# A change to a kernel

A Trainium2 kernel in Tile. Each change is traced through the code before it is run; then its result is given, and at the end why.

## The inputs

The reference program's inputs, by name, type and shape:

~~~text
L0_attn_hidden_states: float32 [8, 256, 128]
L0_attn_Wq: float32 [256, 128]
L0_attn_Wk: float32 [256, 128]
L0_attn_Wv: float32 [1024, 128]
L0_attn_Wo: float32 [128, 1024]
L0_attn_g_weight: float32 [64]
L0_ffn_gate_w: float32 [2, 128]
L0_ffn_w1: float32 [2, 128, 512]
L0_ffn_b1: float32 [2, 512]
L0_ffn_w2: float32 [2, 512, 128]
L0_ffn_b2: float32 [2, 128]
L0_ffn_sw1: float32 [128, 512]
L0_ffn_sb1: float32 [512]
L0_ffn_sw2: float32 [512, 128]
L0_ffn_sb2: float32 [128]
L1_attn_W_qkv: float32 [128, 384]
L1_attn_W_o: float32 [128, 128]
L1_ffn_Wg: float32 [8, 128]
L1_ffn_W1: float32 [8, 256, 128]
L1_ffn_W2: float32 [8, 256, 128]
L1_ffn_W3: float32 [8, 128, 256]
~~~

## The kernel

This version passes the check below. Parts that the changes do not touch are left out, as marked.

~~~python
import math
from contextlib import ExitStack
import numpy as np
import concourse.bass as bass
import concourse.tile as tile
from concourse import mybir
from concourse.masks import make_identity
from concourse._compat import with_exitstack
F32 = mybir.dt.float32
BF16 = mybir.dt.bfloat16
I32 = mybir.dt.int32
AF = mybir.ActivationFunctionType
ALU = mybir.AluOpType
AX = mybir.AxisListType
P = 128
B, T, D = 8, 256, 128
NT = B * T // P
TG = 4
NG = NT // TG
GW = TG * P
NH = 16
FD = 16
HD = 64
DH = 8
HID = 512
E, F = 8, 256
NFC = E * F // P
SN = 2 * TG + E - 1
SW = D + 2
SC = 3 * P
# ... lines 31 to 34 left out
S_GW, S_WG, S_B1, S_G = 0, 2, 10, 22
C_COS, C_SIN, C_M2, C_M4, C_TRI, C_TWO, C_SEL, C_ONE, C_LOW, C_FULL, C_TILE, C_DEST, C_END = 0, 256, 512, 514, 518, 582, 614, 742, 746, 748, 752, 767, 775
# ... lines 37 to 83 left out
):
# ... lines 85 to 87 left out
    cpool = ctx.enter_context(tc.tile_pool(name="const", bufs=1))
    xpool = ctx.enter_context(tc.tile_pool(name="x", bufs=6))
    gpool = ctx.enter_context(tc.tile_pool(name="group", bufs=2))
    hpool = ctx.enter_context(tc.tile_pool(name="hidden", bufs=4))
    spool = ctx.enter_context(tc.tile_pool(name="stat", bufs=4))
# ... lines 93 to 95 left out
    wpool = layer0.enter_context(tc.tile_pool(name="work", bufs=3))
    lpool = layer0.enter_context(tc.tile_pool(name="layer0", bufs=2))
# ... lines 98 to 102 left out
    def bank(name):
        f = turns.pop(0)
        turns.append(f)
        return f(name)
# ... lines 107 to 122 left out
    cst = load(consts, C_END, "cst", nc.gpsimd)
    wv_sb = load(wv, 1024, "wv", nc.scalar, lpool)
    sml = load(small, 23, "sml", nc.gpsimd)
    wo_raw = hpool.tile([P, 8 * D], F32, tag="hid", name="wo_raw")
    nc.scalar.dma_start(wo_raw, wo)
    xs = {0: load_x(0)}
    for g in range(1, NG):
        xts[g] = load_xt(g)
        xs[g] = load_x(g)
    w1_sb = load(w1, 3 * HID, "w1", nc.sync, w0pool)
    w2_sb = load(w2, 3 * HID, "w2", nc.sync, w0pool)
    b2_sb = load(b2, D, "b2", nc.gpsimd)
# ... lines 135 to 137 left out
    ident = cpool.tile([P, P], F32, tag="ident", name="ident")
# ... lines 139 to 142 left out
        t = wpool.tile([P, SC], F32, tag="at", name=name)
# ... lines 144 to 163 left out
    before = cpool.tile([P, P], BF16, tag="before", name="before")
# ... lines 165 to 176 left out
    slots = [
        dram.tile([SN * P, SW], F32, tag=f"slots{g}", name=f"slots{g}") for g in range(NG)
    ]
    answers = [
        dram.tile([2 * GW, D], F32, tag=f"answers{g}", name=f"answers{g}") for g in range(NG)
    ]
    empty = cpool.tile([P, SW], F32, tag="empty", name="empty")
    nc.gpsimd.memset(empty, 0.0)
    nc.gpsimd.memset(empty[:, D + 1 : D + 2], 1e6)
    for t in slots:
        nc.sync.dma_start(
            t.rearrange("(t p) w -> p t w", p=P),
            empty.unsqueeze(1).broadcast_to([P, SN, SW]),
# ... lines 190 to 197 left out
    wo_sb = lpool.tile([P, 8, D], F32, tag="wo", name="wo_sb", bufs=1)
    nc.vector.tensor_scalar_mul(
        wo_sb.rearrange("p c d -> p (c d)"), wo_raw, sml[:, S_G : S_G + 1]
    )
# ... lines 202 to 214 stand in the diff
            nc.tensor.transpose(pt[:, t * P : (t + 1) * P], src[:, t, :], ident)
        if dst is None:
            dst = gpool.tile([P, GW], F32, tag="xT", name=f"xT_{name}")
        if eng is nc.scalar:
            nc.scalar.copy(dst, pt)
        else:
# ... lines 221 to 238 stand in the diff
                mv[:, t, 0:1],
                rs[:, t : t + 1],
                ALU.subtract,
                ALU.mult,
            )
        return y
    SQ_SCALE = 0.25 * math.sqrt(0.5)
    def attention0():
        two = cst[:, C_TWO : C_TWO + 32]
        sel = cst[:, C_SEL : C_SEL + P]
        xsum = spool.tile([P, B], F32, tag="xsum", name="xsum", bufs=1)
        vsum = spool.tile([P, 8, B], F32, tag="vsum", name="vsum", bufs=1)
# ... lines 251 to 256 left out
        def project(g):
            xT = xts[g]
            qTs[g] = lpool.tile([P, 2, GW], F32, tag="qT", name=f"qT_{g}")
            kTs[g] = gpool.tile([P, 4, GW], F32, tag="kT", name=f"kT_{g}")
            vs[g] = [
                hpool.tile([P, 2, NH * HD], F32, tag="hid", name=f"v_{g}_{s}") for s in range(2)
            ]
            def queries(f):
                pq = bank(f"pq_{g}_{f}")
                nc.tensor.matmul(
                    pq, wqk_sb[:, f * P : (f + 1) * P], xT, start=True, stop=True
                )
                nc.scalar.copy(qTs[g][:, f, :], pq)
            def keys(f):
                pk = bank(f"pk_{g}_{f}")
                nc.tensor.matmul(
                    pk, wqk_sb[:, (2 + f) * P : (3 + f) * P], xT, start=True, stop=True
                )
                for j in range(2):
                    nc.vector.tensor_scalar_mul(
                        kTs[g][:, 2 * f + j, :], pk, cst[:, C_M2 + j : C_M2 + j + 1]
                    )
            def values(t, hf):
                pv = bank(f"pv_{g}_{t}_{hf}")
                w = slice(hf * 512, (hf + 1) * 512)
                nc.tensor.matmul(
                    pv, xT[:, t * P : (t + 1) * P], wv_sb[:, w], start=True, stop=True
                )
                nc.scalar.copy(vs[g][t // 2][:, t % 2, w], pv)
            out = []
            for hf in range(2):
                out += [(queries, hf), (keys, hf), (values, 0, hf), (values, 1, hf)]
            out += [(values, t, hf) for hf in range(2) for t in (2, 3)]
            return out
        def sums():
            for g in range(NG):
# ... lines 293 to 310 left out
        def scores(n):
            b, f, j = n // 4, n // 2 % 2, n % 2
            g, c = b // 2, (b % 2) * T
            qT, kT = qTs[g], kTs[g]
            ps = ps_q.tile([P, 4, 512], F32, tag="q", name=f"s_{n}")
# ... lines 316 to 332 left out
            at = wpool.tile([P, 4, SC], F32, tag="at", name=f"at_{n}")
# ... lines 334 to 343 left out
        def attend0(n):
            b, s = n // 4, n % 4
            at, v = ats.pop(n), vs[b // 2][b % 2]
# ... lines 347 to 380 left out
        def norms(b):
# ... lines 382 to 388 left out
            sd = spool.tile([P, 16, 2], F32, tag="sdr", name=f"sdr_{b}")
            nc.scalar.activation(
# ... lines 391 to 393 left out
                bias=eps_rms,
                scale=1.0 / HD,
# ... lines 396 to 398 left out
            rs = lpool.tile([P, 512], F32, tag="rs", name=f"rs_{b}", bufs=1)
            nc.vector.transpose(rs, rt)
            rs0[b] = rs
        def spread(b):
            rows = dram.tile([2, 4, 512], F32, tag="norms", name=f"nr_{b}", bufs=2)
            t = lpool.tile([P, 4, 512], F32, tag="bc", name=f"bc_{b}")
            for j in range(2):
                nc.sync.dma_start(rows[j], rs0[b][j:P:32, :])
            for j in range(2):
                nc.sync.dma_start(
                    t[j * HD : (j + 1) * HD], rows[j : j + 1].broadcast_to([HD, 4, 512])
                )
            for s in range(4):
                rs0[b, s] = t[:, s, :]
        def scaled(b, s):
            if b == B - 1:
                pb = bank(f"pbc_{b}{s}")
                r = slice(32 * s, 32 * s + 32)
                nc.tensor.matmul(pb, sel[r, :], rs0[b][r, :], start=True, stop=True)
            else:
                pb = rs0[b, s]
            yn = ys.pop(4 * b + s)
            nc.vector.tensor_mul(yn, yn, pb)
            ys[b, s] = yn.rearrange("p (c t) -> p c t", c=2)
        def outputs(b, q):
            g, t = b // 2, 2 * (b % 2) + q
            if q == 0:
                pys[b] = bank(f"po_{b}")
# ... lines 427 to 435 left out
            if t == 0:
                rs0["r", g] = gpool.tile([P, TG, D], F32, tag="r", name=f"r0_{g}")
            r = rs0["r", g]
            nc.vector.tensor_add(r[:, t, :], po, xs[g][:, t, :])
            if t == TG - 1:
                xs[g] = layernorm(r, f"a{g}")
        def drain():
            t = [hpool.tile([P, 4, GW], F32, tag="hid", name=f"f0_{i}") for i in range(2)]
            at = {"x0T": t[0][:, 0, :], "x1T": t[0][:, 1, :]}
            ring = [t[0][:, 2, :], t[0][:, 3, :], t[1][:, 0, :], t[1][:, 1, :]]
            used, ps = {"hq": 0, "ps": 0}, []
            def buf(name, _):
                if name in at:
                    return at[name]
                used["hq"] += 1
                return ring[used["hq"] % 4]
            def pbank(_):
                if not ps:
# ... lines 454 to 460 stand in the diff
            f(*a)
        sums()
# ... lines 463 to 474 stand in the diff
            if n == n_steps - 2:
                first0 = drain()
                work += first0[:1]
            if n == n_steps - 1:
                work += first0[1:2]
            if n == n_steps:
                work += first0[2:]
            for b in range(B):
                k = n - 5 - 4 * b
                if k == 0:
                    norms(b)
                    if b < B - 1:
                        spread(b)
                if b < B - 1:
# ... lines 489 to 492 left out
                            scaled(b, s)
                else:
                    if k in (1, 2):
                        scaled(b, 2 * k - 2)
# ... lines 497 to 503 stand in the diff
        def split():
            pd = bank(f"pd_{g}")
            nc.tensor.matmul(pd, gdiff, got["x"], start=True, stop=True)
            got[0] = buf("x0T", g)
            nc.vector.scalar_tensor_tensor(
                got[0], pd, 0.0, got["x"], ALU.is_ge, ALU.mult
            )
            got[1] = buf("x1T", g)
            nc.gpsimd.tensor_sub(got[1], got["x"], got[0])
        def up(n):
            k = (8 + n) % 12
            ph = pbank(f"ph_{g}_{n}")
            nc.tensor.matmul(
                ph,
                w1_sb[:, k * P : (k + 1) * P],
                got[("x", 0, 1)[n // 4]],
                start=True,
                stop=True,
# ... lines 522 to 528 stand in the diff
        def down(n):
            k = (8 + n) % 12
            if n == 0:
                got["o"] = obank(f"pf_{g}")
            nc.tensor.matmul(
                got["o"],
                w2_sb[:, k * P : (k + 1) * P],
                hq.pop(n),
# ... lines 537 to 539 left out
        def back():
            got["y"] = buf("hq", f"{g}_y")
            nc.scalar.activation(got["y"], got["o"], AF.Identity, bias=b2col)
        def ended():
            pt = pbank(f"pb_{g}")
# ... lines 545 to 566 stand in the diff
            [P, GW], F32, tag=name, name=f"{name}_{g}", bufs=3 if name == "hq" else 1
        )
    def o_bank(name):
        return ps_o.tile([P, 512], F32, tag="o", name=name)
# ... lines 571 to 573 left out
        return ps_q.tile([P, 2, 512], F32, tag="q", name=name)[:, 0, :]
    def mid_done():
        nonlocal mpool
        mid_pools.close()
# ... lines 578 to 587 stand in the diff
            lpool.tile([P, 2, P], F32, tag=f"mx{i}", name=f"mx{i}", bufs=1) for i in range(2)
        ]
        for t in maxima:
            nc.gpsimd.memset(t, 0.0)
        vaug = []
        for i in range(2):
            t = lpool.tile([P, TG, NH, 32], F32, tag=f"vaug{i}", name=f"vaug{i}", bufs=1)
            nc.gpsimd.memset(t, 1.0)
            vaug.append(t)
        rows = [slice(32 * i, 32 * i + 32) for i in range(4)]
        def pairs(name):
            return [
                ps_q.tile([P, 2, 512], F32, tag="q", name=f"{name}_{h}") for h in range(2)
            ]
        def inputs(g):
            rot = {}
            def turn():
                rot["x"] = transposed(xs[g], f"b{g}", nc.scalar)
                qT = lpool.tile([P, 2, GW], F32, tag="rq", name=f"rq_{g}")
# ... lines 607 to 613 stand in the diff
                    pq, w[:, n * P : (n + 1) * P], rot["x"], start=True, stop=True
                )
                t = lpool.tile([P, 2, T], F32, tag="part", name=f"part_{g}_{n}{part}")
                nc.vector.scalar_tensor_tensor(
# ... lines 618 to 620 left out
                    cst[:, tab : tab + T].unsqueeze(1).broadcast_to([P, 2, T]),
                    ALU.mult,
                    ALU.mult,
                )
                rot[n, part] = t
                if part == 1:
                    full = lpool.tile([P, GW], F32, tag="rk", name=f"rk_{g}_{n}", bufs=1)
# ... lines 628 to 645 stand in the diff
                    nc.tensor.matmul(
                        pv[:, t * P : (t + 1) * P],
                        rot["x"][:, t * P : (t + 1) * P],
                        wqkv_sb[:, 2 * P : 3 * P],
                        start=True,
                        stop=True,
                    )
                nc.scalar.copy(
# ... lines 654 to 665 stand in the diff
            ps = pairs(f"sa_{b}{part}")
            js = slice(0, 4) if part == 0 else slice(2 * part - 2, 2 * part)
            n_low = (3, 2, 1)[part]
            q = slice(c, c + P) if part == 0 else slice(c + P, c + T)
            k = slice(c, c + P) if part == 0 else slice(c, c + T)
            for i, r in enumerate(rows):
                o = ps[i // 2][:, i % 2, :]
                nc.tensor.matmul(
                    o.rearrange("p (j k) -> p j k", j=js.stop - js.start)[:, :n_low, :],
                    qT[r, 0, q],
                    kT[r, js.start : js.start + n_low, k],
# ... lines 677 to 679 left out
            for i, r in enumerate(rows):
                if part == 1:
                    break
                o = ps[i // 2][:, i % 2, :]
                nc.tensor.matmul(
                    o.rearrange("p (j k) -> p j k", j=js.stop - js.start)[:, n_low, :],
                    qT[r, 1, q],
                    kT[r, 3, k],
# ... lines 688 to 690 left out
            for i in range(4):
                o = ps[i // 2][:, i % 2, :]
# ... lines 693 to 703 left out
            for h in range(2):
                nc.vector.tensor_reduce(
                    mx[:, 2 * h : 2 * h + 2, 3 * js.start : 3 * js.stop - 2 : 3],
                    ps[h].rearrange("p i (j k) -> p i j k", j=js.stop - js.start),
# ... lines 708 to 711 left out
        def turn_maxima(b):
            pt = bank(f"pmx_{b}")
            for q in range(2):
                nc.tensor.transpose(pt[:, q * P : (q + 1) * P], maxima[b % 2][:, q, :], ident)
            qT, c = state[b // 2][0], (b % 2) * T
            qms[b] = lpool.tile([P, 2, T], F32, tag="qm", name=f"qm_{b}")
            for j, rows_free in enumerate((low, high)):
# ... lines 719 to 726 left out
        def weights(b, part):
            kT = state[b // 2][1]
            c = (b % 2) * T
            ps = pairs(f"sb_{b}{part}")
# ... lines 731 to 760 left out
        def attend1(b, j):
# ... lines 762 to 779 left out
            if jj == 1:
                nc.scalar.copy(ysb[b][:, 2 * jp : 2 * jp + 2, :], pa)
        def turned(b, q):
            pt = bank(f"pyt_{b}{q}")
            for j in range(4):
                nc.tensor.transpose(
                    pt[:, j * P : (j + 1) * P], ysb[b][:, j, q * P : (q + 1) * P], ident
                )
            heads = pt.rearrange("p (n r) -> p n r", r=32)
            den = spool.tile([P, NH, 1], F32, tag="den", name=f"den_{b}{q}")
            nc.vector.reciprocal(den, heads[:, :, DH : DH + 1])
            if q == 0:
                aug[b] = lpool.tile([P, 2, D], F32, tag="y1", name=f"y1_{b}")
            nc.vector.tensor_mul(
                aug[b][:, q, :].rearrange("p (n d) -> p n d", d=DH),
                heads[:, :, 0:DH],
                den.broadcast_to([P, NH, DH]),
            )
        def back1(b):
            y = aug.pop(b)
            pt = bank(f"pyu_{b}")
            for q in range(2):
                nc.tensor.transpose(pt[:, q * P : (q + 1) * P], y[:, q, :], ident)
            yTs[b] = lpool.tile([P, T], F32, tag="y1T", name=f"y1T_{b}")
            nc.scalar.copy(yTs[b], pt[:, :T])
        def ended1(b):
            g, s = b // 2, b % 2
            yT = yTs.pop(b)
            po = bank(f"pz_{b}")
# ... lines 809 to 816 left out
            if s == 0:
                rs[g] = gpool.tile([P, TG, D], F32, tag="r", name=f"r2_{g}")
            nc.vector.tensor_add(
                rs[g][:, 2 * s : 2 * s + 2, :],
                po[:, : 2 * P].rearrange("p (q d) -> p q d", q=2),
# ... lines 822 to 845 stand in the diff
                    out=slots[g],
                    out_offset=bass.IndirectOffsetOnAxis(
                        ap=slot_is[g][:, t, r : r + 1], axis=0
                    ),
                    in_=pay[r][:, t, :],
                    in_offset=None,
# ... lines 852 to 872 stand in the diff
            if s == LATE:
                turns.extend([a_bank, q_bank, q_bank])
            if 0 <= b < B:
                if k == 0:
                    turn_maxima(b)
            if k % 2 == 0 and 0 <= b + 1 < B:
                largest(b + 1, k // 2)
            if k % 2 == 1 and 0 <= b < B:
                weights(b, k // 2)
            for f, *a in fixed.pop(s, ()):
# ... lines 883 to 892 stand in the diff
                n = 6
            for _ in range(min(n, len(queue))):
                f, *a = queue.pop(0)
                if f is not None:
                    f(*a)
# ... lines 898 to 911 stand in the diff
                nc.tensor.matmul(
                    pg[:, E * t : E * (t + 1)],
                    got["xT"][:, t * P : (t + 1) * P],
                    sml[:, S_WG : S_WG + E],
# ... lines 916 to 926 stand in the diff
        other = s.unsqueeze(2).broadcast_to(shape)
        own = s.unsqueeze(3).broadcast_to(shape)
        gt = spool.tile(shape, F32, tag="gt", name=f"gt_{g}", bufs=1)
        nc.vector.tensor_tensor(gt, other, own, ALU.is_gt)
        ge = spool.tile(shape, F32, tag="ge", name=f"ge_{g}", bufs=1)
        nc.vector.tensor_tensor(ge, other, own, ALU.is_ge)
        ge_f = ge.rearrange("p t a b -> p t (a b)")
        nc.vector.tensor_mul(
            ge_f,
            ge_f,
            cst[:, C_TRI : C_TRI + E * E].unsqueeze(1).broadcast_to([P, TG, E * E]),
        )
# ... lines 939 to 944 stand in the diff
        ex = spool.tile([P, TG, E], F32, tag="ex", name=f"ex_{g}")
        nc.scalar.activation(ex, s, AF.Exp)
        num = spool.tile([P, TG, E], F32, tag="num", name=f"num_{g}")
        nc.vector.scalar_tensor_tensor(num, rank, 2.0, ex, ALU.is_lt, ALU.mult)
        den = spool.tile([P, TG, 1], F32, tag="gden", name=f"gden_{g}")
        nc.vector.tensor_reduce(den, num, AX.X, ALU.add)
        rec = spool.tile([P, TG, 1], F32, tag="grec", name=f"grec_{g}")
# ... lines 952 to 963 stand in the diff
            nc.vector.tensor_reduce(pay[n][:, :, D : D + 1], w[:, :, n, :], AX.X, ALU.add)
# ... lines 965 to 972 stand in the diff
        nc.tensor.matmul(
            pc[:, : E * (n + 1)],
            before,
            chosen.rearrange("p t e -> p (t e)"),
# ... lines 977 to 979 left out
        for t in range(n):
            nc.tensor.matmul(
                pcv[:, t + 1 :, :],
                ones_bf,
                chosen[:, t : t + 1, :].broadcast_to([P, n - t, E]),
# ... lines 985 to 990 stand in the diff
        nc.vector.tensor_tensor(
            q,
            cnt[:, n, :].unsqueeze(2).broadcast_to([P, E, n]),
            cst[:, C_FULL : C_FULL + n].unsqueeze(1).broadcast_to([P, E, n]),
            ALU.is_gt,
        )
        tiles = spool.tile([P, E], F32, tag="tiles", name=f"tiles_{g}", bufs=1)
        nc.vector.tensor_reduce(tiles, q, AX.X, ALU.add)
        w = spool.tile([P, E, E], F32, tag="cw", name=f"cw_{g}", bufs=1)
        nc.vector.tensor_tensor(
            w,
            tiles.unsqueeze(1).broadcast_to([P, E, E]),
            cst[:, C_TRI : C_TRI + E * E].rearrange("p (a b) -> p a b", a=E),
            ALU.mult,
        )
        base = spool.tile([P, E], F32, tag="base", name=f"base_{g}", bufs=1)
        nc.vector.tensor_reduce(base, w, AX.X, ALU.add)
        place = spool.tile([P, n, E], F32, tag="place", name=f"place_{g}", bufs=1)
        nc.vector.scalar_tensor_tensor(
            place,
            base.unsqueeze(1).broadcast_to([P, n, E]),
            float(P),
            cnt[:, 0:n, :],
            ALU.mult,
            ALU.add,
        )
        pick2 = spool.tile([P, n, 2, E], F32, tag="pick2", name=f"pick2_{g}", bufs=1)
        nc.vector.tensor_tensor(
            pick2, ranked, place.unsqueeze(2).broadcast_to([P, n, 2, E]), ALU.mult
        )
        slot = spool.tile([P, n, 2], F32, tag="slot", name=f"slot_{g}", bufs=1)
        nc.vector.tensor_reduce(slot, pick2, AX.X, ALU.add)
        slot_i = spool.tile([P, n, 2], I32, tag="slot_i", name=f"slot_i_{g}", bufs=2)
        nc.vector.tensor_copy(slot_i, slot)
        nc.vector.tensor_add(base, base, tiles)
        u = spool.tile([P, SN, E], F32, tag="cu", name=f"cu_{g}", bufs=1)
        nc.vector.tensor_tensor(
            u,
            base.unsqueeze(1).broadcast_to([P, SN, E]),
            cst[:, C_TILE : C_TILE + SN].unsqueeze(2).broadcast_to([P, SN, E]),
            ALU.is_le,
        )
        nets = spool.tile([P, SN], F32, tag="nets", name=f"nets_{g}", bufs=1)
        nc.vector.tensor_reduce(nets, u, AX.X, ALU.add)
        nets_i = spool.tile([P, SN], I32, tag="nets_i", name=f"nets_i_{g}", bufs=3)
        nc.vector.tensor_scalar_min(nets_i, nets, float(E - 1))
        return slot_i, nets_i
# ... lines 1038 to 1044 stand in the diff
        def fetch(c):
            k = min(TG, SN - c * TG)
            xg[c] = mpool.tile([P, TG, SW], F32, tag="xg", name=f"xg_{g}{c}", bufs=3)
            nc.sync.dma_start(
                xg[c][:, :k, :],
                slots[g][c * GW : c * GW + k * P, :].rearrange("(t p) w -> p t w", p=P),
            )
        def turn_in(c):
            k = min(TG, SN - c * TG)
            pt = bank(f"px_{g}{c}")
# ... lines 1055 to 1061 stand in the diff
            nc.gpsimd.tensor_copy(di[c][:, :k], xg[c][:, :k, D + 1])
            if c + 2 < n_chunks:
                fetch(c + 2)
        def up(i):
            net[i] = nc.values_load(
                nets_i[0:1, i : i + 1],
# ... lines 1068 to 1070 left out
                skip_runtime_bounds_check_because="a count of at most 8, and no more than 7",
            )
            ph = bank(f"pg_{g}{i}")
            nc.tensor.matmul(
                ph,
                xT[i // TG][:, (i % TG) * P : (i % TG + 1) * P],
                e12_sb[:, bass.ds(net[i], 1), :].rearrange("p e f -> p (e f)"),
# ... lines 1078 to 1098 stand in the diff
            )
        def down(m):
            k = min(2, SN - 2 * m)
            po = bank(f"pd1_{g}{m}")
            yg = mpool.tile([P, 2, D], F32, tag="yg", name=f"yg_{g}{m}", bufs=3)
            for a in range(k):
                i = 2 * m + a
                for c in range(2):
                    nc.tensor.matmul(
                        po[:, a * P : (a + 1) * P],
                        hT[m][:, 2 * a + c, :],
                        e3_sb[:, bass.ds(net[i], 1), c * D : (c + 1) * D].rearrange(
                            "p e d -> p (e d)"
                        ),
                        start=(c == 0),
                        stop=(c == 1),
                    )
            for a in range(k):
# ... lines 1117 to 1123 stand in the diff
                        yg[:, a, :], po[:, a * P : (a + 1) * P], AF.Copy, scale=gt
                    )
                j = nc.gpsimd.indirect_dma_start(
                    out=answers[g],
                    out_offset=bass.IndirectOffsetOnAxis(ap=di[c][:, t : t + 1], axis=0),
                    in_=yg[:, a, :],
                    in_offset=None,
                    bounds_check=2 * GW - 1,
# ... lines 1132 to 1168 stand in the diff
        tc.manual_schedule(engines={mybir.EngineType.PE}),
    ):
        attention0()
    early.close()
    mid_pools = ExitStack()
    route = ctx.enter_context(tc.tile_pool(name="route", bufs=3, reuse_waits="tile"))
    e12_sb = load(e12, 2 * E * F, "e12", nc.sync, route).rearrange("p (e f) -> p e f", e=E)
    e3_sb = load(e3, E * F, "e3", nc.sync, route).rearrange("p (e d) -> p e d", e=E)
    lpool = ctx.enter_context(tc.tile_pool(name="layer1", bufs=2, reuse_waits="tile"))
    midpool = mid_pools.enter_context(tc.tile_pool(name="mid", bufs=1, side="right", reuse_waits="tile"))
    ps_q = ctx.enter_context(tc.tile_pool(name="ps_q", bufs=2, space=bass.MemoryType.PSUM, reuse_waits="tile"))
    ps_a = ctx.enter_context(tc.tile_pool(name="ps_a", bufs=1, space=bass.MemoryType.PSUM, reuse_waits="tile"))
# ... lines 1181 to 1187 stand in the diff
    "x",
    "xt",
    "wqk",
    "wv",
# ... lines 1192 to 1203 left out
def laid_out(i):
# ... lines 1205 to 1213 left out
    return {
        "x": i["L0_attn_hidden_states"].reshape(B * T, D),
        "wqk": np.concatenate([i["L0_attn_Wq"].T, i["L0_attn_Wk"].T], 1),
        "xt": i["L0_attn_hidden_states"].reshape(B * T, D).T,
        "wv": i["L0_attn_Wv"].reshape(NH, HD, D)[HEADS].reshape(NH * HD, D).T,
        "wo": chunks(i["L0_attn_Wo"].T.reshape(NH, HD, D)[HEADS].reshape(NH * HD, D), 8),
# ... lines 1220 to 1230 left out
        "w2": chunks(w2.reshape(12 * P, D), 12),
        "wqkv": np.concatenate([qkv[:, order], qkv[:, 2 * D :]], 1),
        "wsw": qkv[:, order].reshape(D, 2 * NH, 2, DH // 2)[:, :, ::-1].reshape(D, 2 * D),
        "wo1": i["L1_attn_W_o"].reshape(4, 4, DH, D).transpose(1, 0, 2, 3).reshape(D, D),
        "e12": np.concatenate([i["L1_ffn_W1"], i["L1_ffn_W2"]], 1).reshape(2 * E * F, D).T,
        "e3": chunks(i["L1_ffn_W3"].transpose(0, 2, 1).reshape(E * F, D), NFC),
        "consts": shape_constants(),
    }
def kernel(**inputs):
# ... lines 1240 to 1244 left out
    for name in _ORDER:
        a = np.ascontiguousarray(given[name])
        arrays[f"in_{name}"] = a
        args.append(
            nc.dram_tensor(
# ... lines 1250 to 1252 left out
    args.append(nc.dram_tensor("out_0", (B * T, D), F32, kind="ExternalOutput").ap())
# ... lines 1254 to 1257 left out
~~~

## The check

Each version is built for the chip and then run in the instruction-level simulator with its race detector on. The run must end, and the outputs must be finite and agree with the reference within bounds. A version can fail by a data race, a semaphore race, a deadlock, NaN or inf, wrong values, a read of memory that it has not written, or a refusal by the build. The simulator fills memory that was never written with NaN and refuses most reads of bytes that still belong to an earlier tile. Tile gives a tile its slot at its first write; tiles of one tag take their slots in the order in which the code first writes them, while other ready work may be reordered; a deadlock over slots is found when the kernel is built.

## Change 1, to the kernel above

~~~diff
--- before.py
+++ after.py
@@ -202,13 +202,14 @@
     ones3 = cpool.tile([3, 1], F32, tag="ones3", name="ones3")
     nc.gpsimd.memset(ones3, 1.0)
     b2col = cpool.tile([P, 1], F32, tag="b2col", name="b2col")
-    pb = bank("pb")
-    nc.tensor.matmul(pb[:, 0:1], b2_sb, ones3, start=True, stop=True)
-    nc.vector.tensor_copy(b2col, pb[:, 0:1])
     gcol = cpool.tile([P, 1], F32, tag="gcol", name="gcol")
-    nc.vector.tensor_sub(gcol, sml[:, S_GW : S_GW + 1], sml[:, S_GW + 1 : S_GW + 2])
     gdiff = cpool.tile([P, P], F32, tag="gdiff", name="gdiff")
-    nc.vector.tensor_copy(gdiff, gcol.broadcast_to([P, P]))
+    def network_constants():
+        pb = bank("pb")
+        nc.tensor.matmul(pb[:, 0:1], b2_sb, ones3, start=True, stop=True)
+        nc.vector.tensor_copy(b2col, pb[:, 0:1])
+        nc.vector.tensor_sub(gcol, sml[:, S_GW : S_GW + 1], sml[:, S_GW + 1 : S_GW + 2])
+        nc.vector.tensor_copy(gdiff, gcol.broadcast_to([P, P]))
     def transposed(src, name, eng, pbank=None, dst=None):
         pt = (pbank or bank)(f"pt_{name}")
         for t in range(TG):
@@ -221,18 +222,25 @@
             nc.vector.tensor_copy(dst, pt)
         return dst
     def layernorm(r, name, y=None):
-        mv = spool.tile([P, TG, 2], F32, tag="mv", name=f"mv_{name}")
-        for t in range(TG):
+        return scaled_rows(r, name, spreads(r, name), y)
+    def spreads(r, name):
+        n = r.shape[1]
+        mv = spool.tile([P, n, 2], F32, tag="mv", name=f"mv_{name}")
+        for t in range(n):
             st = spool.tile([P, 6], F32, tag="bn", name=f"bn_{name}_{t}")
             nc.vector.bn_stats(st, r[:, t, :])
             nc.vector.bn_aggr(mv[:, t, :], st)
-        sd = spool.tile([P, TG], F32, tag="sd", name=f"sd_{name}")
+        sd = spool.tile([P, n], F32, tag="sd", name=f"sd_{name}")
         nc.scalar.activation(sd, mv[:, :, 1], AF.Sqrt, bias=eps_ln)
-        rs = spool.tile([P, TG], F32, tag="rs", name=f"rs_{name}")
+        rs = spool.tile([P, n], F32, tag="rs", name=f"rs_{name}")
         nc.vector.reciprocal(rs, sd)
+        return mv, rs
+    def scaled_rows(r, name, spread, y=None):
+        mv, rs = spread
+        n = r.shape[1]
         if y is None:
-            y = xpool.tile([P, TG, D], F32, tag="x", name=f"x_{name}")
-        for t in range(TG):
+            y = xpool.tile([P, n, D], F32, tag="x", name=f"x_{name}")
+        for t in range(n):
             nc.vector.tensor_scalar(
                 y[:, t, :],
                 r[:, t, :],
@@ -454,7 +462,7 @@
                     ps.append(ps_q.tile([P, 4, 512], F32, tag="q", name="pf0"))
                 used["ps"] += 1
                 return ps[0][:, used["ps"] % 3, :]
-            return ffn0(0, buf, pbank, lambda _: ps[0][:, 3, :])
+            return ffn0(0, buf, pbank, lambda _: ps[0][:, 3, :], lambda n: n % 2)
         n_steps = 4 * B
         work = project(0)
         for f, *a in work[:4]:
@@ -463,12 +471,14 @@
         work = work[4:]
         for n in range(n_steps + 8):
             if n < n_steps:
-                if n % 8 == 2 and n // 8 + 1 < NG:
+                if n % 8 == 4 and n // 8 + 1 < NG:
                     work += project(n // 8 + 1)
                 scores(n)
             if 1 <= n <= n_steps:
                 attend0(n - 1)
-            for _ in range(2 if n < n_steps else 7):
+            if n == 12:
+                network_constants()
+            for _ in range((2, 2, 1, 1)[n % 4] if n < n_steps else 7):
                 if work:
                     f, *a = work.pop(0)
                     f(*a)
@@ -497,7 +507,7 @@
                         scaled(b, 2 * k - 1)
                     if k in (2, 3):
                         outputs(b, k - 2)
-    def ffn0(g, buf, pbank, obank):
+    def ffn0(g, buf, pbank, obank, even):
         got, hq = {}, {}
         def turn():
             got["x"] = transposed(xs[g], f"f{g}", nc.scalar)
@@ -522,7 +532,7 @@
             )
             h = hq[n] = buf("hq", f"{g}_{n}")
             bias = sml[:, S_B1 + k : S_B1 + k + 1]
-            if n % 3 < 2:
+            if even(n):
                 nc.scalar.activation(h, ph, AF.Relu, bias=bias)
             else:
                 nc.vector.tensor_scalar(h, ph, bias, 0.0, ALU.add, ALU.max)
@@ -545,22 +555,24 @@
             for t in range(TG):
                 w = slice(t * P, (t + 1) * P)
                 nc.tensor.transpose(pt[:, w], got["y"][:, w], ident)
-            r = gpool.tile([P, TG, D], F32, tag="r", name=f"r1_{g}")
+            r = got["r"] = gpool.tile([P, TG, D], F32, tag="r", name=f"r1_{g}")
             nc.vector.tensor_add(r, pt.rearrange("p (t d) -> p t d", t=TG), xs[g])
-            xs[g] = layernorm(r, f"f{g}")
-        out = [(turn,), (split,), (up, 0)]
-        for n in range(1, 12):
-            out += [(up, n), (down, n - 1)]
-        return out + [(down, 11), (back,), (ended,)]
+            got["s"] = spreads(r, f"f{g}")
+        def normed():
+            xs[g] = scaled_rows(got["r"], f"f{g}", got["s"])
+        out = [(turn,), (split,), (up, 0), (up, 1)]
+        for n in range(2, 12):
+            out += [(up, n), (down, n - 2)]
+        return out + [(down, 10), (down, 11), (back,), (ended,), (normed,)]
     def in_line(lists):
-        out = lists[0][:2]
+        out = lists[0][:4]
         for i, pieces in enumerate(lists):
-            body, after = pieces[2:-1], lists[i + 1] if i + 1 < len(lists) else None
-            if i:
-                body = body[1:]
-            if after:
-                body = body[:-3] + after[0:1] + body[-3:] + after[1:3]
-            out += body + pieces[-1:]
+            body, ends = pieces[4:-2], pieces[-2:]
+            if i + 1 < len(lists):
+                after = lists[i + 1]
+                body = body[:-4] + after[0:1] + body[-4:] + after[1:3]
+                ends = ends[:1] + after[3:4] + ends[1:]
+            out += body + ends
         return out
     def mid(name, g):
         return midpool.tile(
@@ -578,10 +590,13 @@
         first.close()
         mpool = ctx.enter_context(tc.tile_pool(name="layer2", bufs=2, side="right", reuse_waits="tile"))
         turns.append(o_bank)
+    slot, later = [0], None
     def second_half():
         fixed, queue = {}, []
-        def at(slot, *piece):
-            fixed.setdefault(slot, []).append(piece)
+        def at(s, *piece):
+            fixed.setdefault(s, []).append(piece)
+        nonlocal later
+        later = at
         qms, prs, aug, ysb, yTs, pas, state, rs = {}, {}, {}, {}, {}, {}, {}, {}
         low, high = cst[:, C_LOW : C_LOW + 1], cst[:, C_LOW + 1 : C_LOW + 2]
         maxima = [
@@ -607,7 +622,6 @@
                 kT = gpool.tile([P, 4, GW], F32, tag="kT", name=f"kr_{g}")
                 state[g] = qT, kT, vaug[g % 2]
             def rotated(n, part):
-                qT, kT, _ = state[g]
                 w, tab = ((wqkv_sb, C_COS), (wsw_sb, C_SIN))[part]
                 pq = bank(f"pr_{g}_{n}_{part}")
                 nc.tensor.matmul(
@@ -628,18 +642,21 @@
                     nc.gpsimd.tensor_add(
                         full.rearrange("p (s t) -> p s t", s=2), rot[n, 0], rot[n, 1]
                     )
-                    if n == 0:
-                        for j, rows_kept in enumerate((high, low)):
-                            nc.scalar.activation(qT[:, j, :], full, AF.Copy, scale=rows_kept)
-                    else:
-                        for j in range(4):
-                            nc.scalar.activation(
-                                kT[:, j, :],
-                                full,
-                                AF.Identity,
-                                scale=cst[:, C_M4 + j : C_M4 + j + 1],
-                                bias=cst[:, C_ONE + j : C_ONE + j + 1],
-                            )
+                    rot[n] = full
+            def masked(n):
+                qT, kT, _ = state[g]
+                if n == 0:
+                    for j, rows_kept in enumerate((high, low)):
+                        nc.scalar.activation(qT[:, j, :], rot[0], AF.Copy, scale=rows_kept)
+                else:
+                    for j in range(4):
+                        nc.scalar.activation(
+                            kT[:, j, :],
+                            rot[1],
+                            AF.Identity,
+                            scale=cst[:, C_M4 + j : C_M4 + j + 1],
+                            bias=cst[:, C_ONE + j : C_ONE + j + 1],
+                        )
             def values():
                 pv = bank(f"pw_{g}")
                 for t in range(TG):
@@ -654,12 +671,13 @@
                     vaug[g % 2][:, :, :, 0:DH].rearrange("p t h d -> p (t h) d"),
                     pv.rearrange("p (n d) -> p n d", d=DH),
                 )
-            s = 12 * g - 10
+            s = 12 * g - 12
             at(s, turn)
             for n in range(2):
-                at(s + 1 + n, rotated, 1 - n, 0)
-                at(s + 1 + n, rotated, 1 - n, 1)
-            at(s + 3, values)
+                at(s + 1 + 2 * n, rotated, 1 - n, 0)
+                at(s + 1 + 2 * n, rotated, 1 - n, 1)
+                at(s + 2 + 2 * n, masked, 1 - n)
+            at(s + 6, values)
         def largest(b, part):
             qT, kT, _ = state[b // 2]
             c = (b % 2) * T
@@ -822,24 +840,25 @@
                 xs[g][:, 2 * s : 2 * s + 2, :],
             )
             if s == 1:
-                pay = [
-                    route.tile([P, TG, SW], F32, tag=f"pay{r}", name=f"pay{g}{r}")
-                    for r in range(2)
-                ]
-                xs[g] = layernorm(rs[g], f"b{g}", pay[0][:, :, 0:D])
-                nc.scalar.copy(pay[1][:, :, 0:D], xs[g])
-                routed(g, pay, 6 * (b + 2) + 2)
-        nets, slot_is, lists = {}, {}, {}
+                at(6 * (b + 2) + 4, normed1, g, spreads(rs[g], f"b{g}"))
+        def normed1(g, spread):
+            pay = [
+                route.tile([P, TG, SW], F32, tag=f"pay{r}", name=f"pay{g}{r}") for r in range(2)
+            ]
+            xs[g] = scaled_rows(rs[g], f"b{g}", spread, pay[0][:, :, 0:D])
+            nc.scalar.copy(pay[1][:, :, 0:D], xs[g])
+            routed(g, pay, 12 * g + 22)
+        nets, slot_is = {}, {}
         def routed(g, pay, s):
-            turn, scores, count = gates(g, xs[g], pay)
-            def counted():
-                slot_is[g], nets[g] = count()
-            at(s + 2, turn)
-            at(s + 3, scores)
-            at(s + 5, counted)
+            turn, scores, chances, count, places = gates(g, xs[g], pay)
+            def placed():
+                slot_is[g], nets[g] = places()
+            late = g == NG - 1
+            for i, piece in zip((1, 2, 3, 4, 5) if late else (2, 3, 4, 5, 7), (turn, scores, count, placed, chances)):
+                at(s + i, piece)
             for t in range(TG):
-                at(s + 7 + t, sent, g, pay, t)
-            at(s + 11, begun, g)
+                at(s + (6 + t // 2 if late else 8 + t), sent, g, pay, t)
+            at(s + (9 if late else 12), begun, g)
         def sent(g, pay, t):
             for r in range(2):
                 i = nc.gpsimd.indirect_dma_start(
@@ -852,21 +871,23 @@
                 )
                 apart(i, f"slots{g}")
         def begun(g):
-            pieces = networks(g, nets[g], lists.pop(g - 1, []))
+            pieces = networks(g, nets[g])
             i = max(len(queue) - 8, 0)
             queue[i:i] = pieces[:2]
             queue.extend(pieces[2:] if i else [(None,)] * 4 + pieces[2:])
-            lists[g] = joined(g)
         for g in range(NG):
             inputs(g)
         for b in range(B):
             at(6 * (b + 1) + 5, turned, b, 0)
             at(6 * (b + 1) + 5, turned, b, 1)
-            at(6 * (b + 2) + 1, back1, b)
-            at(6 * (b + 2) + 2, ended1, b)
-        queue += in_line([ffn0(g, mid, bank, o_bank) for g in range(1, NG)])
-        s = -12
+            at(6 * (b + 2) + 2, back1, b)
+            at(6 * (b + 2) + 3, ended1, b)
+        queue += in_line(
+            [ffn0(g, mid, bank, o_bank, lambda _: slot[0] % 2 == 0) for g in range(1, NG)]
+        )
+        s = -14
         while s < 6 * B or fixed or queue:
+            slot[0] = s
             b, k = s // 6, s % 6
             if s == FREE:
                 mid_done()
@@ -883,10 +904,10 @@
                 f(*a)
             n, left = 0, len(queue)
             if s < FREE and left:
-                ends = [i for i, f in enumerate(queue) if f[0].__name__ == "ended"]
-                n = -(-(ends[0] + 1) // (12 * (NG - len(ends)) - 11 - s))
+                ends = [i for i, f in enumerate(queue) if f[0].__name__ == "normed"]
+                n = -(-(ends[0] + 1) // (12 * (NG - len(ends)) - 13 - s))
             elif s < LATE:
-                n = 2
+                n = 2 - s % 2
             elif s < LAST:
                 n = -(-left // (LAST - s))
             else:
@@ -898,14 +919,11 @@
             if 1 <= k <= 4 and 0 <= b - 1 < B:
                 attend1(b - 1, k - 1)
             s += 1
-        for pieces in lists.pop(NG - 1):
-            for f, *a in pieces:
-                f(*a)
     def gates(g, x3, pay):
         got = {}
         def turn():
             dst = route.tile([P, GW], F32, tag="gT", name=f"gT_{g}", bufs=1)
-            got["xT"] = transposed(x3, f"g{g}", nc.vector, dst=dst)
+            got["xT"] = transposed(x3, f"g{g}", nc.scalar, dst=dst)
         def scores():
             pg = bank(f"pe_{g}")
             for t in range(TG):
@@ -916,11 +934,17 @@
                     start=True,
                     stop=True,
                 )
-            got["chosen"], got["ranked"] = chances(g, pg, pay)
+            got["ranks"] = ranks(g, pg)
         def count():
-            return places(g, got["chosen"], got["ranked"])
-        return turn, scores, count
-    def chances(g, pg, pay):
+            got["counts"] = counts(g, got["ranks"][2])
+        return (
+            turn,
+            scores,
+            lambda: chances(g, *got["ranks"], pay),
+            count,
+            lambda: places(g, got["counts"], got["ranks"][3]),
+        )
+    def ranks(g, pg):
         s = spool.tile([P, TG, E], F32, tag="gs", name=f"gs_{g}")
         nc.vector.tensor_copy(s.rearrange("p t e -> p (t e)"), pg[:, : E * TG])
         shape = [P, TG, E, E]
@@ -939,6 +963,14 @@
         nc.vector.tensor_max(gt, gt, ge)
         rank = spool.tile([P, TG, E], F32, tag="rank", name=f"rank_{g}")
         nc.vector.tensor_reduce(rank, gt, AX.X, ALU.add)
+        chosen = route.tile([P, TG + 1, E], BF16, tag="chosen", name=f"chosen_{g}")
+        nc.gpsimd.memset(chosen[:, TG, :], 0.0)
+        nc.vector.tensor_single_scalar(chosen[:, 0:TG, :], rank, 2.0, op=ALU.is_lt)
+        ranked = route.tile([P, TG, 2, E], F32, tag="ranked", name=f"ranked_{g}")
+        for n in range(2):
+            nc.vector.tensor_single_scalar(ranked[:, :, n, :], rank, float(n), op=ALU.is_equal)
+        return s, rank, chosen, ranked
+    def chances(g, s, rank, chosen, ranked, pay):
         top = spool.tile([P, TG, 1], F32, tag="top", name=f"top_{g}")
         nc.vector.tensor_reduce(top, s, AX.X, ALU.max)
         nc.vector.tensor_sub(s, s, top.broadcast_to([P, TG, E]))
@@ -952,12 +984,6 @@
         nc.vector.reciprocal(rec, den)
         gt = spool.tile([P, TG, E], F32, tag="gate", name=f"gate_{g}")
         nc.vector.tensor_mul(gt, num, rec.broadcast_to([P, TG, E]))
-        chosen = route.tile([P, TG + 1, E], BF16, tag="chosen", name=f"chosen_{g}")
-        nc.gpsimd.memset(chosen[:, TG, :], 0.0)
-        nc.vector.tensor_single_scalar(chosen[:, 0:TG, :], rank, 2.0, op=ALU.is_lt)
-        ranked = route.tile([P, TG, 2, E], F32, tag="ranked", name=f"ranked_{g}")
-        for n in range(2):
-            nc.vector.tensor_single_scalar(ranked[:, :, n, :], rank, float(n), op=ALU.is_equal)
         w = spool.tile([P, TG, 2, E], F32, tag="gw", name=f"gw_{g}")
         nc.vector.tensor_mul(w, ranked, gt.unsqueeze(2).broadcast_to([P, TG, 2, E]))
         for n in range(2):
@@ -965,8 +991,7 @@
             nc.vector.tensor_copy(
                 pay[n][:, :, D + 1], cst[:, C_DEST + n : C_DEST + 2 * TG : 2]
             )
-        return chosen, ranked
-    def places(g, chosen, ranked):
+    def counts(g, chosen):
         n = TG
         pc = bank(f"pc1_{g}")
         pcv = pc[:, : E * (n + 1)].rearrange("p (t e) -> p t e", e=E)
@@ -985,6 +1010,9 @@
                 start=False,
                 stop=(t == n - 1),
             )
+        return pcv
+    def places(g, pcv, ranked):
+        n = TG
         cnt = spool.tile([P, n + 1, E], F32, tag="cnt", name=f"cnt_{g}", bufs=1)
         nc.vector.tensor_copy(cnt, pcv)
         q = spool.tile([P, E, n], F32, tag="cq", name=f"cq_{g}", bufs=1)
@@ -1038,7 +1066,7 @@
     def apart(i, group):
         tc.declare_no_dep(i.ins, group=group, reason="each row is written once")
         tc.add_to_no_dep_group(group, i.ins)
-    def networks(g, nets_i, beside):
+    def networks(g, nets_i):
         xg, xT, h, hT, di, gs, net = {}, {}, {}, {}, {}, {}, {}
         n_chunks = -(-SN // TG)
         n_pairs = -(-SN // 2)
@@ -1055,7 +1083,10 @@
             for t in range(k):
                 nc.tensor.transpose(pt[:, t * P : (t + 1) * P], xg[c][:, t, 0:D], ident)
             xT[c] = mpool.tile([P, GW], F32, tag="xTs", name=f"xTs_{g}{c}")
-            nc.vector.tensor_copy(xT[c][:, : k * P], pt[:, : k * P])
+            if slot[0] % 2 == 0 and slot[0] < LATE:
+                nc.scalar.copy(xT[c][:, : k * P], pt[:, : k * P])
+            else:
+                nc.vector.tensor_copy(xT[c][:, : k * P], pt[:, : k * P])
             gs[c] = spool.tile([P, TG], F32, tag="gs4", name=f"gs4_{g}{c}")
             nc.gpsimd.tensor_copy(gs[c][:, :k], xg[c][:, :k, D])
             di[c] = spool.tile([P, TG], I32, tag="di", name=f"di_{g}{c}")
@@ -1078,21 +1109,24 @@
                 start=True,
                 stop=True,
             )
-            if i % 2 == 0:
-                h[i // 2] = mpool.tile([P, 2, F], F32, tag="hg", name=f"hg_{g}{i}")
+            h[i] = mpool.tile([P, F], F32, tag="hg", name=f"hg_{g}{i}", bufs=4)
             sl = mpool.tile([P, F], F32, tag="sl", name=f"sg_{g}{i}")
-            nc.scalar.activation(sl, ph[:, 0:F], AF.Tanh, scale=0.5)
-            nc.vector.scalar_tensor_tensor(sl, sl, 1.0, ph[:, 0:F], ALU.add, ALU.mult)
-            nc.vector.scalar_tensor_tensor(
-                h[i // 2][:, i % 2, :], sl, 0.5, ph[:, F : 2 * F], ALU.mult, ALU.mult
-            )
+            if slot[0] < LATE:
+                nc.scalar.activation(sl, ph[:, 0:F], AF.Tanh, scale=0.5)
+                nc.vector.scalar_tensor_tensor(sl, sl, 1.0, ph[:, 0:F], ALU.add, ALU.mult)
+                nc.vector.scalar_tensor_tensor(
+                    h[i], sl, 0.5, ph[:, F : 2 * F], ALU.mult, ALU.mult
+                )
+            else:
+                nc.scalar.activation(sl, ph[:, 0:F], AF.Silu)
+                nc.vector.tensor_mul(h[i], ph[:, F : 2 * F], sl)
         def turn(m):
             k = min(2, SN - 2 * m)
             pt = bank(f"pt_{g}{m}")
             for a in range(k):
                 for c in range(2):
                     w = slice((2 * a + c) * P, (2 * a + c + 1) * P)
-                    nc.tensor.transpose(pt[:, w], h[m][:, a, c * P : (c + 1) * P], ident)
+                    nc.tensor.transpose(pt[:, w], h[2 * m + a][:, c * P : (c + 1) * P], ident)
             hT[m] = mpool.tile([P, 4, P], F32, tag="hT", name=f"hT_{g}{m}")
             nc.scalar.copy(
                 hT[m][:, : 2 * k].rearrange("p a q -> p (a q)"), pt[:, : 2 * k * P]
@@ -1117,7 +1151,7 @@
                 i = 2 * m + a
                 c, t = i // TG, i % TG
                 gt = gs[c][:, t : t + 1]
-                if a == 0:
+                if a == 0 and slot[0] >= LATE:
                     nc.vector.tensor_scalar_mul(yg[:, a, :], po[:, a * P : (a + 1) * P], gt)
                 else:
                     nc.scalar.activation(
@@ -1132,37 +1166,55 @@
                     oob_is_err=False,
                 )
                 apart(j, f"answers{g}")
+            if m == n_pairs - 1:
+                joined(g)
         out = [(fetch, 0), (fetch, 1), (turn_in, 0)]
         for m in range(n_pairs + 2):
             for i in (2 * m, 2 * m + 1):
                 if i < SN:
                     out.append((up, i))
-            if m % 2 == 0 and m // 2 + 1 < n_chunks:
-                out.append((turn_in, m // 2 + 1))
+                if i == 2 * m and m % 2 == 0 and m // 2 + 1 < n_chunks:
+                    out.append((turn_in, m // 2 + 1))
             if 0 <= m - 1 < n_pairs:
                 out.append((turn, m - 1))
             if m - 2 >= 0:
                 out.append((down, m - 2))
-            if m > 0 and beside:
-                out += beside.pop(0)
         return out
     def joined(g):
         got = {}
         def fetched():
-            got["y"] = mpool.tile([P, TG, 2, D], F32, tag="yb", name=f"yb_{g}", bufs=1)
+            y = got["y"] = mpool.tile([P, TG, 2, D], F32, tag="yb", name=f"yb_{g}")
+            a = answers[g].rearrange("(t p r) d -> p t r d", t=TG, r=2)
+            if g < NG - 1:
+                nc.sync.dma_start(y, a)
+            else:
+                for t in range(TG):
+                    nc.sync.dma_start(y[:, t], a[:, t])
+        def added(ts):
+            r, y = got["y"][:, ts, 0, :], got["y"][:, ts, 1, :]
+            nc.vector.tensor_add(r, r, y)
+            nc.vector.tensor_add(r, r, xs[g][:, ts, :])
+        def spread(ts):
+            got["s", ts.start] = spreads(got["y"][:, ts, 0, :], f"o{g}{ts.start}")
+        def stored(ts):
+            y = scaled_rows(
+                got["y"][:, ts, 0, :], f"o{g}", got["s", ts.start], got["y"][:, ts, 1, :]
+            )
             nc.sync.dma_start(
-                got["y"], answers[g].rearrange("(t p r) d -> p t r d", t=TG, r=2)
-            )
-        def added():
-            r, y = got["y"][:, :, 0, :], got["y"][:, :, 1, :]
-            nc.vector.tensor_add(r, r, y)
-            nc.vector.tensor_add(r, r, xs[g])
-        def stored():
-            y = layernorm(got["y"][:, :, 0, :], f"o{g}", got["y"][:, :, 1, :])
-            nc.sync.dma_start(
-                out[g * GW : (g + 1) * GW, :].rearrange("(t p) d -> p t d", p=P), y
-            )
-        return [[(fetched,)], [], [], [(added,)], [(stored,)]]
+                out[g * GW + ts.start * P : g * GW + ts.stop * P, :].rearrange(
+                    "(t p) d -> p t d", p=P
+                ),
+                y,
+            )
+        s = slot[0] + 3 - slot[0] % 2
+        later(s, fetched)
+        if g < NG - 1:
+            for i, f in enumerate((added, spread, stored)):
+                later(s + (2 + 2 * i if s < LATE else 1 + i), f, slice(0, TG))
+        else:
+            for h in range(2):
+                for f in (added, spread, stored):
+                    later(s + 1, f, slice(2 * h, 2 * h + 2))
     with (
         layer0,
         tc.tile_pool(name="ps_q", bufs=1, space=bass.MemoryType.PSUM) as ps_q,
@@ -1181,7 +1233,7 @@
     ps_m = ctx.enter_context(tc.tile_pool(name="ps_m", bufs=2, space=bass.MemoryType.PSUM, reuse_waits="tile"))
     ps_o = ctx.enter_context(tc.tile_pool(name="ps_o", bufs=1, space=bass.MemoryType.PSUM, reuse_waits="tile"))
     mpool = None
-    FREE, LATE, LAST = 26, 6 * (B + 1), 6 * (B + 1) + 14
+    FREE, LATE, LAST = 24, 6 * (B + 1), 6 * (B + 1) + 14
     with tc.manual_schedule(engines={mybir.EngineType.PE}):
         second_half()
 _ORDER = [
~~~

### Trace

1. The hunks in order.
- `b2col` and `gdiff` are now built in `network_constants()`, called at `n == 12`. It takes one rotating PSUM bank.
- `layernorm` splits into `spreads` and `scaled_rows`, sized by `r.shape[1]`. Tags: `mv`, `bn`, `sd`, `rs`, `x`.
- `ffn0` gains `even`; the attention loop calls `project` at `n % 8 == 4` and pops 2, 2, 1, 1 pieces.
- `ffn0` pieces: `down` lags `up` by two, plus a `normed` piece; `in_line` is rewritten. Tags: `hq`, `r`, `xT`.
- `slot` and `later` are new; `inputs` gains `masked` and new slots. Tags: `rk`, `part`, `kT`, `rq`, `vaug`.
- `normed1`, `routed`, `gates`, `ranks`, `chances`, `counts` and `places` are split. Tags: `pay0/1`, `chosen`, `ranked`; one bank is held across slots.
- Networks: `hg` is now `[P, F]` bufs 4, Silu after LATE, and engines alternate. `joined` goes through `later`; `yb` has bufs 2. FREE is 24.

2. Are `b2col` and `gdiff` written before their readers? `split` of group 0 is `first0[1:2]`, added at n = 31; `back` comes later. The writes stand at n = 12. The closure writes the outer tiles under their own names, and both are read only in `ffn0`. Closed for data. The bank taken by `pb` shifts the rotation. Whether a bank held by `pys[b]` could be met again depends on left-out lines (98 to 102, 489 to 492), so this stays a small residual.

3. Does projection keep ahead of attention? Project(0) leaves 8 pieces: n = 0 pops queries 1 and keys 1, n = 1 two values, n = 2 and 3 one each, leaving 2. At n = 4, 12 are added and the 2 leftovers popped; n = 5, 6, 7 pop four: queries 0, keys 0, values(0,0), values(1,0). `scores(8)` has f = 0 and finds them. n = 8 pops queries 1 and keys 1 before `scores(10)`; n = 9 pops values(0,1) and (1,1) before `attend0(10)` at n = 11. n = 10 and 11 pop values(2,0) and (3,0) before `attend0(12)` at n = 13; n = 12 pops the last two. The pattern repeats from 12 and 20, so it closes.

4. Does `hq` with bufs 3 survive the longer lag? `(up, n), (down, n - 2)` keeps n-2, n-1 and n live, exactly three. At a join the order is up 11, turn', down 9, down 10, down 11, back, split', up 0', ended, up 1', normed. At up 0' only `y` and h0' are live; up 1' follows `ended`. `x0T` and `x1T` are rewritten by split' after up 11, their last reader. `o_bank` is next taken by down 0', after `back`. In `drain` the ring of four is enough as well.

5. Is `normed` of group g finished before `inputs(g)` starts at slot 12g-12? For g = 1, `12 * 1 - 13 - s` reaches 1 at s = -2, so everything through `normed` is issued there; turn is at slot 0. For g = 3 the end is slot 22, turn is 24, and `mid_done` at FREE = 24 finds the queue empty. For tag `xT` (bufs 2), f2's turn is near -4, b1 runs 0 to 6, and f3's turn is near 8, so there are at most two live.

6. Input timing, with s = 12g-12: rotated(1) s+1, masked(1) s+2, rotated(0) s+3, masked(0) s+4. `rk` has bufs 1, and its first tile is last read at s+2, before s+3 writes the second. `largest(2g, 0)` is at 12g-6, after masked(0) at 12g-8. `values` at 12g-6 rewrites `vaug[g % 2]`; the older reader `attend1(2g-3, 3)` is at 12g-8, and the new reader is at 12g+7. Closed.

7. Routing: `ended1(2g+1)` at 12g+21 schedules `normed1` at 12g+22, a later slot, so nothing is added to a popped key. Non-late: turn +2, scores +3, count +4, placed +5, chances +7, sent +8 to +11, begun +12. Late: +1 to +5, sent +6 and +7, begun +9. `pay` columns D and D+1 are written in `chances` before `sent`. `pcv` stays in PSUM until `cnt` is copied; that Vector copy depends only on matmuls issued earlier, so PE's fixed order makes no cycle.

8. `pay` has bufs 3 and four groups. Can pay30 be written while pay00 is still needed? A network has 3 + 15 + 3 + 8 + 8 = 37 pieces. Network 0 begins at 34 with 41 entries; 18 are popped by slot 45, leaving 23, and two fetches are put in at index 15, so its last `down` is the 25th. Slots 46 to 53 pop 12, then 54 to 57 pop 4 each, so it comes in slot 57. `joined(0)` gives s = 59: fetch 59, added 60. `normed1(3)` is at 58, so pay30's first write stands in the code before the last read of pay00. Is that a cycle? `added(0)` needs the fetch, which needs downs issued by slot 57. PE meets the gate turn of group 3 only at 59. Only PE is manually scheduled, so the Vector add and the sync DMA are ready work that may go ahead of the blocked write. No cycle, though this is the tightest point.

9. `joined` calls `later(s...)` with s at least slot+2, so it lies in the future. At slot 67 the queue is divided by 1 and emptied; joined(2) and joined(3) both land on 69, using the two `yb` slots. joined(1) stores by about 68. Group 3 does added, spread, stored per half, with `stored` writing column 1 after `added` read it. Output rows `g * GW + ts.start * P` cover each half once.

10. `hg`, bufs 4: up 2m and 2m+1 precede turn(m-1), giving four live. `turn_in` 2 follows up 4 and `turn_in` 3 follows up 8, after the readers of the replaced `xTs`. Bytes of `hg` are unchanged; `yb` adds 4 KiB, and the total cannot be formed from the printed lines.

11. Arithmetic: (tanh(x/2)+1)·x·0.5·u equals silu(x)·u. `tensor_mul(h[i], ph, sl)` has one PSUM input, which the Trainium skill's PSUM page allows, and Silu is in its ScalarE function list. `places` has its own local `slot`, which does not touch the outer list.

12. No certain fault appears. The riskiest new access is pay30's slot against `added(0)`, closed by `tc.manual_schedule(engines={mybir.EngineType.PE})` leaving Vector and sync free. The residuals are a slot deadlock through the bank rotation at n = 12, and space for `yb`. The forecast is a pass.

Verdict before the run: it passes the check (chance of passing: 73 in 100).

### Result

The version passed the check. It also gave the right result on a Trainium2 chip.

## Why change 1 passed

A near version deadlocked:

~~~text
DeadlockException: Deadlock detected!
Tile yb_3_5522 (needed by I-5523, InstDMACopy from kernel.py::1192) is waiting for a slot of tag 'yb' of pool 'layer2' (bufs=1); all of that tag's slots are held by yb_2_5520.
If the tiles on a line above must be live at the same time, raise bufs= for their tag or give some of them another tag.
  line 1306, in kernel: with tile.TileContext(nc) as tc:
~~~

From that version to this one:

~~~diff
--- before.py
+++ after.py
@@ -678,5 +678,5 @@
                 at(s + 1 + 2 * n, rotated, 1 - n, 1)
                 at(s + 2 + 2 * n, masked, 1 - n)
-            at(s + 2, values)
+            at(s + 6, values)
         def largest(b, part):
             qT, kT, _ = state[b // 2]
@@ -1184,5 +1184,5 @@
         got = {}
         def fetched():
-            y = got["y"] = mpool.tile([P, TG, 2, D], F32, tag="yb", name=f"yb_{g}", bufs=1)
+            y = got["y"] = mpool.tile([P, TG, 2, D], F32, tag="yb", name=f"yb_{g}")
             a = answers[g].rearrange("(t p r) d -> p t r d", t=TG, r=2)
             if g < NG - 1:
@@ -1211,5 +1211,5 @@
         if g < NG - 1:
             for i, f in enumerate((added, spread, stored)):
-                later(s + 2 + 2 * i, f, slice(0, TG))
+                later(s + (2 + 2 * i if s < LATE else 1 + i), f, slice(0, TG))
         else:
             for h in range(2):
~~~

The tightest place is `yb` for groups 2 and 3. `begun(3)` stands in slot 67, where six entries of the older queue still wait. `LAST - s` is 1, so the queue is emptied and both `joined` calls give 69. `fetched(2)` and `fetched(3)` then stand before any reader of `yb_2`. The `added`, `spread` and `stored` pieces of group 3 all stand in slot 70, while `spread(2)` stands in 71, or 73 in the near version.

The code rule is that tiles of one tag are first written in code order. With `bufs=1`, `yb_3` needs `yb_2` released, which needs `stored(2)`, hence its `mv`, `bn`, `sd` and `rs` tiles. Those come after group 3's tiles of the same tags, which need `yb_3`. The message names `yb_3_5522` and `yb_2_5520`; the statistics half of the cycle is likely, because the message does not print it.

Dropping `bufs=1` gives the pool's two slots. `yb_3` then follows `yb_1`, whose `stored` stands in slot 68, before both fetches. The new `1 + i` spacing alone would leave `spread(2)` in 71, still behind slot 70 (not run).

The near version also had `at(s + 2, values)`, rewriting `vaug[g % 2]` at 12g-10, before `attend1(2g-3, 3)` at 12g-8. That would give wrong values (not run to that point). `at(s + 6, values)` prevents it.

The trace in hindsight. The forecast was right. Step 9 decided it: both `joined` calls land on 69, "using the two `yb` slots". It did not say what one slot would do, and step 12 ranked `pay30` first instead. Recounted: 37 pieces, 41 entries, 23 left at 46, last `down` of network 0 in slot 57, `added(0)` at 60, and `joined(1)` stored at 68. One detail of step 5 is false: by the printed pop counts f2's turn is in slot -6, not near -4, and f3's turn is in slot 6, after `values` of group 1, not near 8. Its conclusion of at most two live `xT` tiles still holds. Step 8's conclusion holds since `added(0)` takes no statistics tile, a point it left unsaid. The `pb` bank doubt in step 2 rests on left-out lines, and the space doubt in step 10 on a total that cannot be formed; the pass settles both. Step 6 already closed the `vaug` order.

To carry over. When deferred pieces of two groups share a tag, list their slots for the last two groups. Check whether the later group's tiles of any other shared tag come before the work that releases the earlier group's slot.
